# A change to a kernel

A Trainium2 kernel in raw Bass. Each change is traced through the code before it is run; then its result is given, and at the end why.

## The inputs

From the reference program:

~~~python
kernel_name = 'mk_adj_preln_d2_adj_r2_4a18cd'
_drawn_inputs = setup_inputs
def setup_inputs(seed: int=0):
    np.random.seed(seed)
    _w = jnp.asarray
    def _rec_inputs():
        import jax
        import jax.numpy as jnp
        _gk = jax.random.key(seed)
        x = -0.0005207 + 1.001 * jax.random.normal(jax.random.fold_in(_gk, 1), (2048, 256), jnp.float32)
        _w = (1.0 + jnp.arange(2048, dtype=jnp.float32)) ** (-0.5)
        _w = _w / _w.mean()
        _pij = jnp.clip(0.0078125 * _w[:, None] * _w[None, :], 0.0, 1.0)
        _a = jax.random.uniform(jax.random.fold_in(_gk, 2), (2048, 2048)) < _pij
        _af = _a.astype(jnp.float32)
        adj = _af
        return (x, adj)
    x, adj = _rec_inputs()
    def _L0_gnn_setup():
        import jax, jax.numpy as jnp
        import numpy as np
        N = 2048
        INPUT_DIM = 256
        KEY_DIM = 64
        OUT_DIM = 256
        N_HEADS = 8
        IDENTITY_BIAS = 0.01
        MASK_VAL = 1e+16
        def _xavier(key, shape, gain=np.sqrt(2.0)):
            std = gain * np.sqrt(2.0 / (shape[-2] + shape[-1]))
            return jax.random.normal(key, shape, dtype=jnp.float32) * np.float32(std)
        key = jax.random.key(seed)
        kx, ka, kk, kq, kv, ko = jax.random.split(key, 6)
        node_matrix = jax.random.normal(kx, (N, INPUT_DIM), dtype=jnp.float32)
        adjacency_matrix = jax.random.bernoulli(ka, 0.01, (N, N)).astype(jnp.float32)
        Wks = _xavier(kk, (N_HEADS, INPUT_DIM, KEY_DIM))
        Wqs = _xavier(kq, (N_HEADS, INPUT_DIM, KEY_DIM))
        Wvs = _xavier(kv, (N_HEADS, INPUT_DIM, KEY_DIM))
        Wo = _xavier(ko, (N_HEADS, KEY_DIM, OUT_DIM))
        return {'node_matrix': node_matrix, 'adjacency_matrix': adjacency_matrix, 'Wks': Wks, 'Wqs': Wqs, 'Wvs': Wvs, 'Wo': Wo}
    _L0_gnn_all = _L0_gnn_setup()
    _L0_gnn_in = {k: v for k, v in _L0_gnn_all.items() if k in ('Wks', 'Wqs', 'Wvs', 'Wo')}
    del _L0_gnn_all
    def _L1_gnn_setup():
        import jax, jax.numpy as jnp
        import numpy as np
        EPS = 1e-08
        key = jax.random.key(seed)
        k1, k2, k3, k4 = jax.random.split(key, 4)
        N, IN, OUT = (4096, 256, 256)
        x = jax.random.normal(k1, (N, IN), dtype=jnp.float32)
        adj = jax.random.uniform(k2, (N, N), dtype=jnp.float32)
        W = jax.random.normal(k3, (OUT, IN), dtype=jnp.float32) * (1.0 / np.sqrt(IN))
        b = jax.random.normal(k4, (OUT,), dtype=jnp.float32) * 0.01
        return {'x': x, 'adj': adj, 'W': W, 'b': b}
    _L1_gnn_all = _L1_gnn_setup()
    _L1_gnn_in = {k: v for k, v in _L1_gnn_all.items() if k in ('W', 'b')}
    del _L1_gnn_all
    return {'x': x, 'adj': adj, 'L0_gnn_Wks': _L0_gnn_in['Wks'], 'L0_gnn_Wqs': _L0_gnn_in['Wqs'], 'L0_gnn_Wvs': _L0_gnn_in['Wvs'], 'L0_gnn_Wo': _L0_gnn_in['Wo'], 'L1_gnn_W': _L1_gnn_in['W'], 'L1_gnn_b': _L1_gnn_in['b']}
def setup_inputs(seed=0):
    import zlib
    import numpy as np
    out = dict(_drawn_inputs(seed))
    spreads = {}
    factors = {'L1_gnn_b': 8.0}
    for name, (base, spread) in spreads.items():
        noise = np.random.default_rng([zlib.crc32(name.encode()), seed]).standard_normal(out[name].shape)
        drawn = base * np.exp(spread * noise) if base else spread * noise
        out[name] = jnp.asarray(drawn.astype(out[name].dtype))
    for name, factor in factors.items():
        out[name] = (out[name] * factor).astype(out[name].dtype)
    return out
~~~

## The kernel

This version passes the check below. Parts that the changes do not touch are left out, as marked.

~~~python
import concourse.bass as bass
from concourse import mybir
from contextlib import ExitStack
LAG = 3
LAG_BUFS = 4
LEAD = 3
PIECES = (1.3, 1.3, 0.65, 0.65)
AHEAD = (1.3, 7.8, 14.3, 20.8)
SPACING = 0.99
def place_jobs(jobs, steps):
    places, at = [], 0.0
    for _ in range(steps):
        for piece in PIECES:
            at += piece
            places.append(at)
    rest = (at - AHEAD[-1] - 3.0) / (len(jobs) - len(AHEAD)) * SPACING
    out, p = [[] for _ in places], 0
    for n, job in enumerate(jobs):
        want = AHEAD[n] if n < len(AHEAD) else AHEAD[-1] + 3.0 + (n - len(AHEAD)) * rest
        while places[p] < want - 1e-6:
            p += 1
        out[p].append(job)
    return out
def aux_jobs(blocks, tiles_per_block, halves):
    jobs = [("proj", 0), ("proj", 1), ("value", 0)]
    rows = []
    for a in range(blocks * tiles_per_block * halves):
        jobs.append(("max", a))
        if (a + 1) % (2 * tiles_per_block * halves) == 0:
            rows.append((a + 2, (a + 1) // (2 * tiles_per_block * halves) - 1))
        if rows and a == rows[0][0]:
            jobs.append(("crow", rows.pop(0)[1]))
    assert [b for _, b in rows] == [blocks // 2 - 1]
    return jobs
def adj_preln_kernel(nc, x, adj, Wks, Wqs, Wvs, Wo, W1, b1, out):
# ... lines 36 to 38 left out
    ALU = mybir.AluOpType
    ACT = mybir.ActivationFunctionType
    N, D = x.shape
    H, _, KD = Wqs.shape
    P = 128
    NT = N // P
    KT = D // P
    HK = H * KD
    CT = HK // P
    QB = 512
    NB = N // QB
    TB = QB // P
    MP = NT // 2
    ST = NB * MP
    HALF = 1024
    LN_EPS, DEG_EPS = 1e-5, 1e-8
    BIG = float(2 ** 53)
    MASK_STEP, DIAG_EPS = mask_constants()
    WS = 64.0
    VW = 2 * KD + 1
    JOBS = aux_jobs(NB, TB, N // HALF)
    NJ = len(JOBS) + 1
    POS = {job: i for i, job in enumerate(JOBS)}
    CROW_LAST = ("crow", NB // 2 - 1)
    PERIOD = JOBS[:LEAD] + [CROW_LAST] + JOBS[LEAD:]
    def job(h, kind, i):
        if (kind, i) == CROW_LAST:
            return (h + 1) * NJ + (LEAD - 1 if not (isinstance(h, int) and h == H - 1) else -1)
        n = POS[(kind, i)]
        if isinstance(h, int) and h == 0:
            return n
        return h * NJ + n - (n < LEAD)
    at_slot = place_jobs(PERIOD, ST)
    def out_step(t):
        return MP + LAG + 1 + 2 * t
    IN_LOOP = (ST - MP - LAG - 1) // 2
    def out_tile(s):
        t = (s - out_step(0)) // 2
        return t if s >= out_step(0) and s % 2 == out_step(0) % 2 and t < NT else None
    RESTORE = {8: [(0, 0), (0, 1)], 10: [(0, 2), (0, 3)], 20: [(1, 0)], 22: [(1, 1)], 24: [(1, 2)],
               26: [(1, 3)], 28: [(2, 0)], 30: [(2, 1)]}
    RESTORE_LATE = [(2, 2), (2, 3)] + [(3, k) for k in range(NT // TB)]
    def head0_jobs(t):
        first = 0 if t == 3 else 2 * (t - 1)
        jobs = [n for n, (kind, i) in enumerate(JOBS) if kind == "max" and first <= i < 2 * t]
        lo, hi = jobs[0], jobs[-1] + 1
        if JOBS[lo - 1][0] == "crow" and lo > 0:
            lo -= 1
        if JOBS[hi - 1:hi] and t == NT:
            hi = len(JOBS)
        mine = JOBS[lo:hi]
        cut = max(1, len(mine) - 1)
        return mine[:cut], mine[cut:]
    def pool_step(s):
        return s % 2 == 1
    def lo_count(h, s):
        mine = sum(pool_step(k) for k in range(s + 1))
        total = sum(pool_step(k) for k in range(ST))
        return h * (ST - total) + (s + 1 - mine), h * total + mine
    adj_rows = adj.rearrange("(t p) m -> t p m", p=P)
    x_rows = x.rearrange("(t p) d -> p t d", p=P)
    out_rows = out.rearrange("(t p) d -> p t d", p=P)
    mask_dram = nc.dram_tensor("mask_rows", (NT, P, N), bf16, kind="Internal").ap()
    ctx = ExitStack()
    with ctx:
        def sb(name, shape, dt):
            return ctx.enter_context(nc.sbuf_tensor(name, shape, dt))
        def pb(name, shape, dt):
            return ctx.enter_context(nc.psum_tensor(name, shape, dt))
        def sem(name):
            return ctx.enter_context(nc.semaphore(name))
        mask_T = sb("mask_T", [P, NT, N], bf16)
        mask_row = sb("mask_row", [P, 2, N], bf16)
        packs = sb("packs", [P, 2, 4, N], fp16)
        split_hi = sb("split_hi", [P, HALF], fp16)
        split_lo = sb("split_lo", [P, HALF], fp16)
        values = sb("values", [P, 2, NT, VW], fp16)
        hT = sb("hT", [P, 2, KT, N], fp16)
        wqk = sb("wqk", [P, 2, KT, H, 2 * KD], fp16)
        wv = sb("wv", [P, 2, KT, HK], fp16)
        work = sb("work", [P, 6 * 1024], fp32)
        heads_out = sb("heads_out", [P, NT, HK], fp32)
        junk = sb("junk", [P, HALF], bf16)
        id32 = sb("id32", [P, P], fp32)
        id16 = sb("id16", [P, P], fp16)
        idb = sb("idb", [P, P], bf16)
        mask_id = sb("mask_id", [P, P], fp16)
        diag_floor = sb("diag_floor", [P, P], bf16)
        cmax = sb("cmax", [P, 2, NT, N // QB], fp32)
        c16 = sb("c16", [P, 2, NT], fp16)
        o_lo = sb("o_lo", [P, TB, KD], fp32)
        o_sum = sb("o_sum", [P, TB, KD], fp32)
        o_rec = sb("o_rec", [P, TB], fp32)
        stats = sb("stats", [P, NT, 6], fp32)
        mv = sb("mv", [P, NT, 2], fp32)
        ve = sb("ve", [P, NT], fp32)
        root = sb("root", [P, NT], fp32)
        rstd = sb("rstd", [P, NT], fp32)
        newton = sb("newton", [P, NT], fp32)
        shift = sb("shift", [P, NT], fp32)
        deg = sb("deg", [P, NT], fp32)
        deg_root = sb("deg_root", [P, NT], fp32)
        dis = sb("dis", [P, NT], fp32)
        adj_diag = sb("adj_diag", [P, NT], fp32)
        def kA(p): return packs[:, p, 0, :]
        def kB(p): return packs[:, p, 1, :]
        def qA(p): return packs[:, p, 2, :]
        def qB(p): return packs[:, p, 3, :]
        def prob(s): return work[:, 1024 * (s % 2):1024 * (s % 2) + 1024]
        def prob_hi(s): return work[:, 2048 + 512 * (s % LAG_BUFS):2560 + 512 * (s % LAG_BUFS)].bitcast(fp16)
        def prob_lo(s): return work[:, 4096 + 512 * (s % LAG_BUFS):4608 + 512 * (s % LAG_BUFS)].bitcast(fp16)
        x_in = work[:, 0:NT * D].rearrange("p (t d) -> p t d", d=D)
        h_in = x_in
        wqk_in = work[:, NT * D:NT * D + KT * HK * 2].rearrange("p (t h c) -> p t h c", t=KT, h=H)
        NA = 3
        heads_flat = heads_out[:, :, :].rearrange("p t c -> p (t c)")
        rows_in = heads_flat[:, 0:NA * N].rearrange("p (b m) -> p b m", b=NA)
        wv_in = heads_flat[:, NA * N:NA * N + KT * HK].rearrange("p (t c) -> p t c", t=KT)
        NM = 6
        mask_packs = packs[:, 1, :, :].bitcast(bf16)
        def mask_buf(t):
            return mask_packs[:, t % NM, :] if t % NM < 4 else mask_row[:, t % NM - 4, :]
        def masks_stored(eng):
            for i in range(NM):
                eng.wait_ge(mask_stored[i], 16 * len(range(i, NT, NM)))
        late = wqk[:, :, :, :, :].rearrange("p a t h c -> p (a t h c)").bitcast(fp32)
        wo = late[:, 0:CT * D].rearrange("p (c d) -> p c d", d=D)
        w1_in = late[:, CT * D:(CT + KT) * D].rearrange("p (t d) -> p t d", d=D)
        bias = late[:, (CT + KT) * D:(CT + KT + 1) * D]
        w1T = wv[:, :, :, :].rearrange("p a t c -> p (a t c)").bitcast(fp32)[:, 0:KT * D]\
            .rearrange("p (t d) -> p t d", d=D)
        x2 = packs[:, 0, :, :].rearrange("p a n -> p (a n)").bitcast(fp32)\
            .rearrange("p (t d) -> p t d", d=D)
        g_split = hT[:, :, :, :].rearrange("p a b n -> p (a b n)")\
            .rearrange("p (t a d) -> p t a d", a=2, d=D)
        wo_parts = mask_row[:, 0, :].bitcast(fp16).rearrange("p (a c d) -> p a c d", a=2, d=D)
        even_values = values[:, 0, :, :].rearrange("p t c -> p (t c)")
        def o_parts(t): return even_values[:, 2 * HK * (t % 2):2 * HK * (t % 2 + 1)]
        def ot_sb(t): return (split_hi if t % 2 == 0 else split_lo)[:, :]
        def g_f(g): return work[:, 1024 * (g % 2):1024 * (g % 2) + 1024]
        def agg_sb(b): return work[:, 1024 * b + 2048:1024 * b + 3072]
        scores_ps = [pb(f"scores_ps{i}", [P, 2, QB], fp32) for i in range(2)]
        aux_ps = pb("aux_ps", [P, 2, QB], fp32)
        acc_ps = pb("acc_ps", [P, 2, QB], fp32)
        acc = acc_ps[:, :, :].rearrange("p b (j c) -> p (b j) c", c=QB // 2)
        aux_flat = aux_ps[:, :, :].rearrange("p b c -> p (b c)")
        acc_flat = acc_ps[:, :, :].rearrange("p b c -> p (b c)")
        ot_ps = aux_ps[:, 0, :].bitcast(fp16)
        wo_ps = aux_ps[:, 1, 0:D]
        def sc_flat(i): return scores_ps[i % 2][:, :, :].rearrange("p b c -> p (b c)")
        def group_ps(g):
            return (sc_flat(0), sc_flat(1), aux_flat, acc_flat)[g]
        def agg_ps(b):
            return (scores_ps[0], scores_ps[1], aux_ps, acc_ps)[b][:, :, :]
        def y_ps(t):
            return scores_ps[t // 2 % 2][:, t % 2, 0:D]
        def sc_bf(i): return sc_flat(i).bitcast(bf16)
        w_loaded = sem("w_loaded")
        late_loaded = sem("late_loaded")
        x_parts = [sem(f"x_parts{i}") for i in range(4)]
        rows_loaded = [sem(f"rows_loaded{i}") for i in range(NA)]
        mask_loaded = [sem(f"mask_loaded{i}") for i in range(2)]
        mask_stored = [sem(f"mask_stored{i}") for i in range(NM)]
        x_again = sem("x_again")
        out_stored = sem("out_stored")
        consts = sem("consts")
        order_dve = sem("order_dve")
        order_pool = sem("order_pool")
        var_ready = sem("var_ready")
        root_ready = sem("root_ready")
        rstd_ready = sem("rstd_ready")
# ... lines 210 to 218 left out
        maskT_filled = sem("maskT_filled")
        maskT_act = sem("maskT_act")
        maskT_dve = sem("maskT_dve")
        aux_ready = sem("aux_ready")
        aux_done = sem("aux_done")
# ... lines 224 to 253 left out
        NC = 5
        @block.sync
        def _(sp):
# ... lines 257 to 265 left out
            def store_mask(t):
                sp.wait_ge(mask_built, t + 1)
                sp.dma_start(mask_dram[t], mask_buf(t)[:, :]).then_inc(mask_stored[t % NM], 16)
# ... lines 269 to 279 left out
            def mask_rows(h):
                for t in range(NT):
                    if t >= 2:
                        sp.wait_ge(aux_done, 2 * job(h, "max", 2 * t - 3) + 2)
                    elif not (isinstance(h, int) and h == 1):
                        sp.wait_ge(aux_done, 2 * job(h - 1, "max", 2 * (NT + t) - 3) + 2)
                    sp.dma_start(mask_row[:, t % 2, :], mask_dram[t]).then_inc(mask_loaded[t % 2], 16)
# ... lines 287 to 302 left out
        def _(pool):
# ... lines 304 to 310 left out
                            fill=DIAG_EPS, base=0, pattern=[[-1, P]], channel_multiplier=1).then_inc(consts, 1)
            pool.wait_ge(consts, 2)
            g.tensor_copy(id16[:, :], id32[:, :]).then_inc(consts, 1)
            g.tensor_copy(idb[:, :], id32[:, :]).then_inc(consts, 1)
            g.tensor_scalar(mask_id[:, :], id32[:, :], MASK_STEP, None, ALU.mult).then_inc(consts, 1)
            def low_parts(h, last=False):
                for s in range(ST):
                    t = out_tile(s + 1)
                    if last and t is not None:
                        pool.wait_ge(o_hi_ready, t + 1)
                        g.tensor_tensor(o_parts(t)[:, HK:2 * HK], heads_out[:, t, :], o_parts(t)[:, 0:HK],
                                        ALU.subtract).then_inc(o_lo_pool, 1)
                    if pool_step(s):
                        pool.wait_ge(hi_done, h * ST + s + 1)
                        g.tensor_tensor(prob_lo(s), prob(s), prob_hi(s), ALU.subtract).then_inc(lo_pool, 1)
            masks_stored(pool)
            pool.wait_ge(maskT_filled, NT)
            pool.wait_ge(aux_done, 2 * job(0, "max", 2 * NT - 1) + 2)
            g.memset(packs[64:65, 1, 1, :], -1.0).then_inc(order_pool, 1)
            pool.wait_ge(order_pool, 3)
            low_parts(0)
            with pool.Fori(0, (H - 2) // 2) as i:
                low_parts(2 * i + 1)
                low_parts(2 * i + 2)
            low_parts(H - 1, True)
            pool.wait_ge(late_loaded, 48)
            for b in range(NB):
                pool.wait_ge(g_norm, b + 1)
                rows = x2[:, b * TB:(b + 1) * TB, :]
                g.tensor_tensor(rows, rows, bias.rearrange("p (o d) -> p o d", o=1).to_broadcast([P, TB, D]),
                                ALU.add).then_inc(x2b_ready, 1)
        @block.scalar
        def _(act):
            a = nc.scalar
            for half in range(2):
                cols = slice(half * NT // 2, (half + 1) * NT // 2)
                act.wait_ge(var_ready, half + 1)
                a.activation(root[:, cols], ve[:, cols], ACT.Sqrt).then_inc(root_ready, 1)
            def raw_mask(t):
                act.wait_ge(rows_loaded[t % NA], 16 * (t // NA + 1))
                if t >= NM:
                    act.wait_ge(mask_stored[t % NM], 16 * (t // NM))
                    act.wait_ge(maskT_filled, t - NM + 1)
                    act.wait_ge(aux_done, 2 * job(0, "max", 2 * (t - NM) + 1) + 2)
                a.activation(mask_buf(t)[:, :], rows_in[:, t % NA, :], ACT.Copy, scale=BIG, bias=-BIG,
                             accum_out=deg[:, t:t + 1]).then_inc(mask_raw, 1)
            def keep_mask_T(t):
                act.wait_ge(maskT_filled, t + 1)
                a.activation(mask_T[:, 0:MP, t * P:(t + 1) * P],
                             sc_bf(t)[:, 0:HALF].rearrange("p (m q) -> p m q", q=P), ACT.Copy).then_inc(maskT_act, 1)
            for t in range(NT):
                if t % 8 == 0:
                    act.wait_ge(rstd_ready, t // 8 + 1)
                last = a.activation(h_in[:, t, :], x_in[:, t, :], ACT.Relu,
                                    bias=shift[:, t:t + 1], scale=rstd[:, t:t + 1])
                if t % 8 == 7:
                    last.then_inc(norm_done, 1)
            for g in range(2 * KT):
                half, t = g // KT, g % KT
                act.wait_ge(tr_done, g + 1)
                a.activation(hT[:, 0, t, half * HALF:(half + 1) * HALF], group_ps(g), ACT.Copy).then_inc(tr_hi, 1)
                if g == KT - 1:
                    raw_mask(0)
            raw_mask(1)
            for t in range(2, NT + 2):
                if t < NT:
                    raw_mask(t)
                keep_mask_T(t - 2)
            def probabilities(h, first):
                for s in range(ST):
                    n = h * ST + s
                    act.wait_ge(scores_ready, n + 1)
                    if not first or s >= 2:
                        ps = s - 2 if s >= 2 else s - 2 + ST
                        dve_n, pool_n = lo_count(h if s >= 2 else h - 1, ps)
                        if pool_step(ps):
                            act.wait_ge(lo_pool, pool_n)
                        else:
                            act.wait_ge(lo_dve, dve_n)
                    a.activation(prob(s), sc_flat(s), ACT.Exp).then_inc(exp_done, 1)
                    if not first or s >= LAG_BUFS:
                        act.wait_ge(pv_done, n - LAG_BUFS + 1)
                    act.wait_ge(exp_done, n + 1)
                    a.activation(prob_hi(s), prob(s), ACT.Copy).then_inc(hi_done, 1)
            probabilities(0, True)
            with act.Fori(0, (H - 2) // 2) as i:
                probabilities(2 * i + 1, False)
                probabilities(2 * i + 2, False)
            probabilities(H - 1, False)
            def keep_heads_T(t):
                act.wait_ge(ot_filled, t + 1)
                act.wait_ge(wo_done, t - 1)
                a.activation(ot_sb(t), ot_ps, ACT.Copy).then_inc(ot_act, 1)
            def block_roots(n, first, end):
                cols = slice(first * TB, end * TB)
                act.wait_ge(var_ready, 4 + n)
                a.activation(root[:, cols], ve[:, cols], ACT.Sqrt).then_inc(root_ready, 1)
            def normalise(n, b):
                act.wait_ge(rstd_ready, 3 + n)
                if b >= 2:
                    act.wait_ge(g_ready, b - 1)
                for u in range(TB):
                    k = b * TB + u
                    last = a.activation(g_f(b)[:, u * D:(u + 1) * D], x2[:, k, :], ACT.Relu,
                                        bias=shift[:, k:k + 1], scale=rstd[:, k:k + 1])
                last.then_inc(g_norm, 1)
                act.wait_ge(g_norm, b + 1)
                a.activation(g_split[:, b * TB:(b + 1) * TB, 0, :],
                             g_f(b).rearrange("p (t d) -> p t d", d=D), ACT.Copy).then_inc(g_hi, 1)
            act.wait_ge(var_ready, 3)
            a.activation(deg_root[:, :], deg[:, :], ACT.Sqrt).then_inc(root_ready, 1)
# ... lines 422 to 435 left out
            for b in range(NB):
                act.wait_ge(agg_done, b + 1)
                a.activation(agg_sb(b), agg_ps(b).rearrange("p b c -> p (b c)"), ACT.Copy).then_inc(agg_ready, 1)
        @block.vector
        def _(dve):
            v = nc.vector
            chain = {"base": 0, "n": 0}
            def link(ins):
                chain["n"] += 1
                return ins.then_inc(order_dve, 1)
            def settle():
                dve.wait_ge(order_dve, chain["base"] + chain["n"])
            def newton_rsqrt(y, r, value, w):
                link(v.reciprocal(y, r))
                settle()
                link(v.tensor_tensor(w, y, y, ALU.mult))
                settle()
                link(v.tensor_tensor(w, w, value, ALU.mult))
                settle()
                link(v.tensor_scalar(w, w, -0.5, 1.5, ALU.mult, ALU.add))
                settle()
                link(v.tensor_tensor(y, y, w, ALU.mult))
                settle()
# ... lines 459 to 477 left out
            for src, dst, q in ((wqk_in[:, :, :, 0:KD], wqk[:, :, :, :, 0:KD], True),
                                (wqk_in[:, :, :, KD:2 * KD], wqk[:, :, :, :, KD:2 * KD], False),
                                (wv_in, wv[:, :, :, :], False)):
                scale = WS * KD ** -0.5 if q else WS
                for t in range(KT):
                    link(v.tensor_scalar(dst[:, 0, t], src[:, t], scale, None, ALU.mult))
# ... lines 484 to 488 left out
            for g in range(2 * KT):
                half, t = g // KT, g % KT
                cols = slice(half * HALF, (half + 1) * HALF)
                dve.wait_ge(tr_hi, g + 1)
                v.tensor_tensor(hT[:, 1, t, cols], group_ps(g), hT[:, 0, t, cols], ALU.subtract).then_inc(tr_used, 1)
            def drain(h, kind, i, par, in_loop, masks_here=False):
                n = job(h, kind, i)
                if kind == "proj":
                    for c in range(2):
# ... lines 498 to 501 left out
                        v.scalar_tensor_tensor(out=split_lo[:, part], in0=aux_ps[:, c, :], scalar=1.0 / WS,
                                               in1=split_hi[:, part], op0=ALU.mult, op1=ALU.subtract)\
                            .then_inc(aux_done, 1)
                    cols = slice(i * HALF, (i + 1) * HALF)
                    dve.wait_ge(aux_done, 2 * n + 2)
                    if in_loop and i == 0 and not (isinstance(h, int) and h == 1):
                        dve.wait_ge(scores_ready, (h - 1) * ST)
                    v.tensor_copy(kA(par)[0:64, cols], split_hi[64:128, :])
# ... lines 510 to 512 left out
                    v.tensor_copy(qB(par)[0:64, cols], split_hi[0:64, :])
                    v.tensor_copy(kB(par)[0:64, cols], split_lo[64:128, :]).then_inc(packs_ready, 1)
                    dve.wait_ge(packs_ready, 2 * h + i + 1)
                elif kind == "value":
                    vals = values[:, par, :, :]
                    src = aux_flat.rearrange("p (m k) -> p m k", k=KD)
                    if in_loop and not (isinstance(h, int) and h == 1):
                        dve.wait_ge(pv_done, (h - 1) * ST)
                    dve.wait_ge(aux_ready, 2 * n + 2)
                    link(v.tensor_scalar(vals[:, :, KD:2 * KD], src, 1.0 / WS, None, ALU.mult))
                    settle()
                    v.scalar_tensor_tensor(out=vals[:, :, 0:KD], in0=src, scalar=1.0 / WS,
                                           in1=vals[:, :, KD:2 * KD], op0=ALU.mult, op1=ALU.subtract)\
                        .then_inc(aux_done, 2)
                elif kind == "max":
                    t, half = i // 2, i % 2
                    if not masks_here and half == 0:
                        dve.wait_ge(mask_loaded[t % 2], 16 * ((h - 1) * (NT // 2) + t // 2 + 1))
                    rows = mask_buf(t)[:, :] if masks_here else mask_row[:, t % 2, :]
                    for c in range(2):
                        quarter = 2 * half + c
                        dve.wait_ge(aux_ready, 2 * n + 1 + c)
                        if in_loop:
                            dve.sem_inc(max_begun, 1)
                        v.tensor_tensor_reduce(out=junk[:, c * QB:(c + 1) * QB], in0=aux_ps[:, c, :],
                                               in1=rows[:, quarter * QB:(quarter + 1) * QB],
                                               scale=1.0, scalar=-3e38, op0=ALU.add, op1=ALU.max,
                                               accum_out=cmax[:, par, t, quarter:quarter + 1]).then_inc(aux_done, 1)
                    if i % (4 * TB) == 4 * TB - 1:
                        tiles = slice(i // (4 * TB) * 2 * TB, (i // (4 * TB) + 1) * 2 * TB)
                        dve.wait_ge(aux_done, 2 * n + 2)
                        v.tensor_reduce(out=c16[:, par, tiles], in_=cmax[:, par, tiles, :],
                                        axis=mybir.AxisListType.X, op=ALU.max).then_inc(c_ready, 1)
                else:
                    dve.wait_ge(aux_ready, 2 * n + 2)
                    v.tensor_copy(qB(par)[64:65, i * HALF:(i + 1) * HALF], aux_flat[0:1, :]).then_inc(aux_done, 2)
            dve.wait_ge(consts, NC)
            def finish_mask(t):
                blk = mask_buf(t)[:, t * P:(t + 1) * P]
                dve.wait_ge(mask_raw, t + 1)
                if t >= 1:
                    dve.wait_ge(mask_built, t)
                link(v.tensor_tensor_reduce(out=o_sum[:, 0:P // KD, :].rearrange("p t k -> p (t k)"), in0=blk,
                                            in1=id32[:, :], scale=1.0, scalar=0.0, op0=ALU.mult, op1=ALU.add,
                                            accum_out=adj_diag[:, t:t + 1]))
                settle()
                v.tensor_tensor(blk, blk, diag_floor[:, :], ALU.max).then_inc(mask_built, 1)
            def keep_mask_T(t):
                dve.wait_ge(maskT_filled, t + 1)
                v.tensor_copy(mask_T[:, MP:NT, t * P:(t + 1) * P],
                              sc_bf(t)[:, HALF:2 * HALF].rearrange("p (m q) -> p m q", q=P)).then_inc(maskT_dve, 1)
            finish_mask(0)
            for t, (kind, i) in enumerate(JOBS[0:3]):
                finish_mask(t + 1)
                if t >= 1:
                    keep_mask_T(t - 1)
                drain(0, kind, i, 0, False)
            for t in range(3, NT + 1):
                before, after = head0_jobs(t)
                if t + 1 < NT:
                    finish_mask(t + 1)
                for kind, i in before:
                    drain(0, kind, i, 0, False, masks_here=True)
                keep_mask_T(t - 1)
                for kind, i in after:
                    drain(0, kind, i, 0, False, masks_here=True)
            masks_stored(dve)
            def evacuate(h, b):
                settle()
                link(v.reciprocal(o_rec[:, :], acc[:, :, 2 * KD]))
                link(v.tensor_copy(o_lo[:, :, :], acc[:, :, 0:KD]))
                settle()
                v.tensor_tensor(o_sum[:, :, :], acc[:, :, KD:2 * KD], o_lo[:, :, :], ALU.add).then_inc(acc_used, 1)
                dve.wait_ge(acc_used, NB * h + b + 1)
                link(v.tensor_tensor(heads_out[:, b * TB:(b + 1) * TB, bass.ds(h * KD, KD)], o_sum[:, :, :],
                                     o_rec[:, :].rearrange("p (t o) -> p t o", o=1).to_broadcast([P, TB, KD]),
                                     ALU.mult))
            def split_heads(t, both):
                settle()
                if t >= 2:
                    dve.wait_ge(ot_filled, t - 1)
                v.tensor_copy(o_parts(t)[:, 0:HK], heads_out[:, t, :]).then_inc(o_hi_ready, 1)
                if both:
                    dve.wait_ge(o_hi_ready, t + 1)
                    v.tensor_tensor(o_parts(t)[:, HK:2 * HK], heads_out[:, t, :], o_parts(t)[:, 0:HK],
                                    ALU.subtract).then_inc(o_lo_dve, 1)
            def keep_heads_T(t):
                dve.wait_ge(ot_filled, t + 1)
                if t >= 2:
                    dve.wait_ge(wo_done, t - 1)
                v.tensor_copy(ot_sb(t), ot_ps).then_inc(ot_dve, 1)
            def residual(t):
                dve.wait_ge(wo_done, t + 1)
                v.scalar_tensor_tensor(out=x2[:, t, :], in0=wo_ps, scalar=1.0 / WS, in1=x2[:, t, :],
                                       op0=ALU.mult, op1=ALU.add).then_inc(x2_done, 1)
                dve.wait_ge(x2_done, t + 1)
                link(v.bn_stats(stats[:, t, :], x2[:, t, :]))
                settle()
                link(v.bn_aggr(mv[:, t, :], stats[:, t, :]))
            def variances(first, end):
                cols = slice(first * TB, end * TB)
                settle()
                v.tensor_scalar(ve[:, cols], mv[:, cols, 1], LN_EPS, None, ALU.add).then_inc(var_ready, 1)
            def scales(n, first, end):
                cols = slice(first * TB, end * TB)
                dve.wait_ge(root_ready, 4 + n)
                newton_rsqrt(rstd[:, cols], root[:, cols], ve[:, cols], newton[:, cols])
                link(v.scalar_tensor_tensor(out=rstd[:, cols], in0=rstd[:, cols], scalar=0.25, in1=dis[:, cols],
                                            op0=ALU.mult, op1=ALU.mult))
                settle()
                v.scalar_tensor_tensor(out=shift[:, cols], in0=mv[:, cols, 0], scalar=-1.0, in1=rstd[:, cols],
                                       op0=ALU.mult, op1=ALU.mult).then_inc(rstd_ready, 1)
            def low_g(b):
                dve.wait_ge(g_hi, b + 1)
                v.tensor_tensor(g_split[:, b * TB:(b + 1) * TB, 1, :], g_f(b).rearrange("p (t d) -> p t d", d=D),
                                g_split[:, b * TB:(b + 1) * TB, 0, :], ALU.subtract).then_inc(g_ready, 1)
            def restore(b, k):
                if k == 0:
                    dve.wait_ge(scores_ready, (H - 1) * ST + (b + 1) * MP)
                part = mask_T[:, k * TB:(k + 1) * TB, b * QB:(b + 1) * QB]
                link(v.tensor_scalar(part, part, 1.0 / BIG, 1.0, ALU.mult, ALU.add))
                if k == NT // TB - 1:
                    settle()
                    for t in range(b * TB, (b + 1) * TB):
                        blk = mask_T[:, t, t * P:(t + 1) * P]
                        v.scalar_tensor_tensor(out=blk, in0=idb[:, :], scalar=adj_diag[:, t:t + 1], in1=blk,
                                               op0=ALU.mult, op1=ALU.add).then_inc(adjT_ready, 1)
            def last_head(s):
# ... lines 641 to 645 left out
                if s == 7:
# ... lines 647 to 652 left out
                    v.scalar_tensor_tensor(out=lo, in0=flat, scalar=WS, in1=hi, op0=ALU.mult,
                                           op1=ALU.subtract).then_inc(wo_split, 1)
                if s == MP + 3:
                    dve.wait_ge(w1_tr, 1)
                    v.tensor_copy(w1T.rearrange("p a b -> p (a b)"), aux_ps[:, 1, :]).then_inc(w1_used, 1)
                for b, k in RESTORE.get(s, ()):
                    restore(b, k)
            LINKS = 3 * NB + 5
            links0 = chain["n"]
            def period(h, par, first, last):
                if not first:
                    chain["base"], chain["n"] = LINKS * h + (links0 - 3), 0
                def low(hh, st):
                    if not pool_step(st):
                        dve.wait_ge(hi_done, hh * ST + st + 1)
                        v.tensor_tensor(prob_lo(st), prob(st), prob_hi(st), ALU.subtract).then_inc(lo_dve, 1)
                def drains(slot):
                    for kind, i in at_slot[slot]:
                        if (kind, i) == CROW_LAST:
                            drain(h, kind, i, par, True)
                        elif not last:
                            drain(h + 1, kind, i, 1 - par, True)
                for s in range(ST):
# ... lines 676 to 678 left out
                    if s >= 1:
                        low(h, s - 1)
                    if last and out_tile(s + 1) is not None:
                        split_heads(out_tile(s + 1), False)
                    drains(4 * s + 1)
                    drains(4 * s + 2)
                    if last and out_tile(s) is not None:
                        keep_heads_T(out_tile(s))
                    if (s - LAG) % MP == MP - 1 and s >= LAG:
                        dve.wait_ge(pv_done, h * ST + s - LAG + 1)
                        evacuate(h, (s - LAG) // MP)
                    if s == LAG - 1 and not first:
                        dve.wait_ge(pv_done, h * ST)
                        evacuate(h - 1, NB - 1)
                    if last and out_tile(s - 1) is not None:
                        if s == out_step(0) + 1:
                            dve.wait_ge(x_again, 16)
# ... lines 696 to 699 left out
                low(h, ST - 1)
                if not last:
                    want = LINKS - (3 if first else 0)
                    assert chain["n"] - (links0 if first else 0) == want, (chain["n"], want)
            period(0, 0, True, False)
            with dve.Fori(0, (H - 2) // 2) as i:
# ... lines 706 to 744 left out
        def _(pe):
# ... lines 746 to 757 left out
            TERMS = ((0, 0), (1, 0), (0, 1))
            def fill(h, kind, i, par, in_loop):
                n = job(h, kind, i)
                if kind == "max" and i == 0:
                    pe.wait_ge(packs_ready, 2 * h + 2)
                if kind == "crow":
                    pe.wait_ge(c_ready, NB // 2 * h + i + 1)
                def bank(c):
                    if in_loop or n >= 1:
                        pe.wait_ge(aux_done, 2 * n - 1 + c)
                if kind == "proj":
                    for c in range(2):
                        bank(c)
                        if in_loop:
                            pe.sem_inc(proj_begun, 1)
                        cols = slice(i * HALF + c * QB, i * HALF + (c + 1) * QB)
                        steps = [(t, wp, hp) for t in range(KT) for wp, hp in TERMS]
                        for k, (t, wp, hp) in enumerate(steps):
                            weights = wqk[:, wp, t, :, :].rearrange("p h c -> p (h c)")
                            last = m.matmul(aux_ps[:, c, :], weights[:, bass.ds(h * 2 * KD, 2 * KD)],
                                            hT[:, hp, t, cols], start=(k == 0), stop=(k == len(steps) - 1))
                        last.then_inc(aux_ready, 1)
                elif kind == "value":
                    bank(1)
                    for u in range(NT):
                        steps = [(t, wp, hp) for t in range(KT) for wp, hp in TERMS]
                        for k, (t, wp, hp) in enumerate(steps):
                            last = m.matmul(aux_flat[:, u * KD:(u + 1) * KD], hT[:, hp, t, u * P:(u + 1) * P],
                                            wv[:, wp, t, bass.ds(h * KD, KD)],
                                            start=(k == 0), stop=(k == len(steps) - 1))
                    last.then_inc(aux_ready, 2)
                elif kind == "max":
                    t, half = i // 2, i % 2
                    for c in range(2):
                        k0 = half * HALF + c * QB
                        bank(c)
                        m.matmul(aux_ps[:, c, :], qA(par)[:, t * P:(t + 1) * P], kA(par)[:, k0:k0 + QB],
                                 start=True, stop=True).then_inc(aux_ready, 1)
                else:
                    bank(1)
                    for u in range(2 * TB):
                        t = i * 2 * TB + u
                        last = m.matmul(aux_flat[0:1, u * P:(u + 1) * P], c16[:, par, t:t + 1],
                                        id16[:, :], start=True, stop=True)
                    last.then_inc(aux_ready, 2)
            def transpose_mask(t):
                pe.wait_ge(mask_built, t + 1)
                if t >= 2:
                    pe.wait_ge(maskT_act, t - 1)
                    pe.wait_ge(maskT_dve, t - 1)
                for u in range(NT):
                    last = m.transpose(sc_bf(t)[:, u * P:(u + 1) * P], mask_buf(t)[:, u * P:(u + 1) * P],
                                       idb[:, :])
                last.then_inc(maskT_filled, 1)
            for t, (kind, i) in enumerate(JOBS[0:3]):
                transpose_mask(t)
                fill(0, kind, i, 0, False)
            for t in range(3, NT + 1):
                before, after = head0_jobs(t)
                for kind, i in before:
                    fill(0, kind, i, 0, False)
                if t < NT:
                    transpose_mask(t)
                for kind, i in after:
                    fill(0, kind, i, 0, False)
            pe.wait_ge(maskT_act, NT)
            pe.wait_ge(maskT_dve, NT)
            def scores(h, s, par, first, a):
                b, pair = s // MP, s % MP
                if s % (2 * MP) == 0 and a == 0:
                    pe.wait_ge(aux_done, 2 * job(h, "crow", b // 2) + 2)
                if a == 0 and (not first or s >= 2):
                    pe.wait_ge(exp_done, h * ST + s - 1)
                q = slice(b * QB, (b + 1) * QB)
                t = 2 * pair + a
                k = slice(t * P, (t + 1) * P)
                dst = scores_ps[s % 2][:, a, :]
                m.matmul(dst, kA(par)[:, k], qA(par)[:, q], start=True, stop=False)
                m.matmul(dst, kB(par)[0:65, k], qB(par)[0:65, q], start=False, stop=False)
                last = m.matmul(dst, mask_id[:, :], mask_T[:, t, q], start=False, stop=True)
                if a == 1:
                    last.then_inc(scores_ready, 1)
            def weigh(h, s, par, first, a):
                b, pair = s // MP, s % MP
                dve_n, pool_n = lo_count(h, s)
                if a == 0 and pool_step(s):
                    pe.wait_ge(lo_pool, pool_n)
                elif a == 0:
                    pe.wait_ge(lo_dve, dve_n)
                if pair == 0 and a == 0 and not (first and b == 0):
                    pe.wait_ge(acc_used, NB * h + b)
                t = 2 * pair + a
                for u in range(TB):
                    cols = slice(a * QB + u * P, a * QB + (u + 1) * P)
                    m.matmul(acc[:, u, 0:VW], prob_hi(s)[:, cols], values[:, par, t, :],
                             start=(t == 0 and u % 2 == 0), stop=False, skip_group_check=True)
                    last = m.matmul(acc[:, u, KD:VW], prob_lo(s)[:, cols], values[:, par, t, KD:VW],
                                    start=False, stop=(t == NT - 1), skip_group_check=True)
                if a == 1:
                    last.then_inc(pv_done, 1)
            def heads_T_kept(t):
                if t < NT - TB:
                    pe.wait_ge(ot_dve, t + 1)
                else:
                    pe.wait_ge(ot_act, t - (NT - TB) + 1)
            def transpose_w1():
                pe.wait_ge(late_loaded, 48)
                pe.wait_ge(aux_done, 2 * job(H - 1, *CROW_LAST) + 2)
                for t in range(KT):
                    for u in range(KT):
                        last = m.transpose(aux_ps[:, 1, t * D + u * P:t * D + (u + 1) * P],
                                           w1_in[:, u, t * P:(t + 1) * P], id32[:, :])
                last.then_inc(w1_tr, 1)
            def transpose_heads(t):
                if t <= IN_LOOP:
                    pe.wait_ge(o_lo_pool, t + 1)
                else:
                    pe.wait_ge(o_lo_dve, t - IN_LOOP)
                if t == 0:
                    pe.wait_ge(aux_done, 2 * job(H - 1, *CROW_LAST) + 2)
                else:
                    heads_T_kept(t - 1)
                for u in range(2 * CT):
                    last = m.transpose(ot_ps[:, u * P:(u + 1) * P], o_parts(t)[:, u * P:(u + 1) * P], id16[:, :])
                last.then_inc(ot_filled, 1)
            def project_out(t):
                heads_T_kept(t)
                if t == 0:
                    pe.wait_ge(wo_split, 1)
                    pe.wait_ge(w1_used, 1)
                else:
                    pe.wait_ge(x2_done, t)
                steps = [(c, wp, op) for c in range(CT) for wp, op in TERMS]
                for k, (c, wp, op) in enumerate(steps):
                    last = m.matmul(wo_ps, ot_sb(t)[:, op * HK + c * P:op * HK + (c + 1) * P],
                                    wo_parts[:, wp, c, :], start=(k == 0), stop=(k == len(steps) - 1))
                last.then_inc(wo_done, 1)
            def period(h, par, first, last):
                def fills(slot):
                    for kind, i in at_slot[slot]:
                        if (kind, i) == CROW_LAST:
                            fill(h, kind, i, par, True)
                        elif not last:
                            fill(h + 1, kind, i, 1 - par, True)
                for s in range(ST):
                    for a in range(2):
                        scores(h, s, par, first, a)
                        fills(4 * s + a)
                        if last and a == 1 and out_tile(s) is not None:
                            transpose_heads(out_tile(s))
                    for a in range(2):
                        if s >= LAG:
                            weigh(h, s - LAG, par, first, a)
                        elif not first:
                            weigh(h - 1, ST + s - LAG, 1 - par, False, a)
                        fills(4 * s + 2 + a)
                        if last and a == 0 and out_tile(s - 1) is not None:
                            project_out(out_tile(s - 1))
                    if last and s == MP + 1:
                        transpose_w1()
            period(0, 0, True, False)
# ... lines 919 to 929 left out
            def aggregate(b, t):
                for c in range(KT):
                    for part in range(2):
                        last = m.matmul(agg_ps(b)[:, c, :], g_split[:, t, part, c * P:(c + 1) * P],
                                        mask_T[:, t, b * QB:(b + 1) * QB],
                                        start=(t == 0 and part == 0), stop=(t == NT - 1 and part == 1))
                if t == NT - 1:
                    last.then_inc(agg_done, 1)
            def first_blocks(t):
                if t % TB == 0:
                    pe.wait_ge(g_ready, t // TB + 1)
                for b in range(2):
                    aggregate(b, t)
            def transform(b):
                pe.wait_ge(agg_ready, max(b + 1, 2))
                for u in range(TB):
                    if b * TB + u >= 4:
                        pe.wait_ge(y_ready, b * TB + u - 3)
                    for c in range(KT):
                        last = m.matmul(y_ps(b * TB + u),
                                        agg_sb(b)[:, c * QB + u * P:c * QB + (u + 1) * P],
                                        w1T[:, c, :], start=(c == 0), stop=(c == KT - 1))
                    last.then_inc(y_done, 1)
# ... lines 953 to 983 left out
_INS = ['x', 'adj', 'L0_gnn_Wks', 'L0_gnn_Wqs', 'L0_gnn_Wvs', 'L0_gnn_Wo', 'L1_gnn_W', 'L1_gnn_b']
_OUTS = [((2048, 256), 'float32')]
def kernel(**inputs):
# ... lines 987 to 992 left out
    for name in _INS:
        a = _np.ascontiguousarray(inputs[name])
        arrays[f"in_{name}_dram"] = a
        args.append(nc.dram_tensor(f"in_{name}_dram", a.shape, _mybir.dt.from_np(a.dtype), kind="ExternalInput").ap())
    for i, (shape, dtype) in enumerate(_OUTS):
        dt = _mybir.dt.from_np(_np.dtype(dtype))
        args.append(nc.dram_tensor(f"out_{i}_dram", shape, dt, kind="ExternalOutput").ap())
# ... lines 1000 to 1004 left out
~~~

## The check

Each version is built for the chip and then run in the instruction-level simulator with its race detector on. The run must end, and the outputs must be finite and agree with the reference within bounds. A version can fail by a data race, a semaphore race, a deadlock, NaN or inf, wrong values, a read of memory that it has not written, or a refusal by the build. The simulator fills memory that was never written with NaN and refuses most reads of bytes that still belong to an earlier tile.

## Change 1, to the kernel above

~~~diff
--- before.py
+++ after.py
@@ -155,6 +155,7 @@
         rows_in = heads_flat[:, 0:NA * N].rearrange("p (b m) -> p b m", b=NA)
         wv_in = heads_flat[:, NA * N:NA * N + KT * HK].rearrange("p (t c) -> p t c", t=KT)
         NM = 6
+        MA = 12
         mask_packs = packs[:, 1, :, :].bitcast(bf16)
         def mask_buf(t):
             return mask_packs[:, t % NM, :] if t % NM < 4 else mask_row[:, t % NM - 4, :]
@@ -356,8 +357,8 @@
                              accum_out=deg[:, t:t + 1]).then_inc(mask_raw, 1)
             def keep_mask_T(t):
                 act.wait_ge(maskT_filled, t + 1)
-                a.activation(mask_T[:, 0:MP, t * P:(t + 1) * P],
-                             sc_bf(t)[:, 0:HALF].rearrange("p (m q) -> p m q", q=P), ACT.Copy).then_inc(maskT_act, 1)
+                a.activation(mask_T[:, 0:MA, t * P:(t + 1) * P],
+                             sc_bf(t)[:, 0:MA * P].rearrange("p (m q) -> p m q", q=P), ACT.Copy).then_inc(maskT_act, 1)
             for t in range(NT):
                 if t % 8 == 0:
                     act.wait_ge(rstd_ready, t // 8 + 1)
@@ -559,8 +560,8 @@
                 v.tensor_tensor(blk, blk, diag_floor[:, :], ALU.max).then_inc(mask_built, 1)
             def keep_mask_T(t):
                 dve.wait_ge(maskT_filled, t + 1)
-                v.tensor_copy(mask_T[:, MP:NT, t * P:(t + 1) * P],
-                              sc_bf(t)[:, HALF:2 * HALF].rearrange("p (m q) -> p m q", q=P)).then_inc(maskT_dve, 1)
+                v.tensor_copy(mask_T[:, MA:NT, t * P:(t + 1) * P],
+                              sc_bf(t)[:, MA * P:NT * P].rearrange("p (m q) -> p m q", q=P)).then_inc(maskT_dve, 1)
             finish_mask(0)
             for t, (kind, i) in enumerate(JOBS[0:3]):
                 finish_mask(t + 1)
~~~

### Trace

1. Hunks in order.
 - Hunk 1 adds the constant `MA = 12`. No existing `MA` is visible in the printed lines; `MP = NT // 2 = 8` keeps its other uses.
 - Hunk 2, scalar `keep_mask_T(t)`: destination `mask_T[:, 0:12, ...]`, source `sc_bf(t)[:, 0:1536]`, increment `maskT_act`.
 - Hunk 3, vector `keep_mask_T(t)`: destination `mask_T[:, 12:16, ...]`, source `sc_bf(t)[:, 1536:2048]`, increment `maskT_dve`.

2. Shapes. `NT = 16`, `P = 128`. The scalar source is 1536 bf16, rearranged to (12, 128), and the destination is 12 tiles of 128 columns. The vector source is 512 bf16, giving (4, 128), against tiles 12 to 15. Together they cover 0 to 2047 once, with no gap and no overlap in `mask_T`. No value is lost, and nothing unwritten is read: `transpose_mask` writes all sixteen 128-column pieces before `last.then_inc(maskT_filled, 1)`.

3. Operand legality. The outputs are bf16 in SBUF, and the PSUM accesses are reads starting at bytes 0 and 3072, both element-aligned. A scalar read across two banks already occurs in `a.activation(prob(s), sc_flat(s), ACT.Exp)`, and the Trainium skill's advanced-details page says trn2 can read several PSUM banks with one instruction. Legality gives no fault.

4. Release of the PSUM buffer. For `t >= 2`, the PE waits `maskT_act >= t - 1` and `maskT_dve >= t - 1` before rewriting `scores_ps[t % 2]`. At t=2 both need 1, so both copies of tile 0 are complete. At t=9 both need 8, covering tile 7. At t=15 both need 14, covering tile 13. After the loop, both must reach `NT` before scores begin. Moving the split leaves these sufficient, since both engines are always awaited.

5. Which banks does each engine touch? `scores_ps[i]` is `[P, 2, 512]` fp32: 4096 bytes per partition, two banks of 2048 bytes. Viewed as bf16, the first bank is columns 0 to 1023 and the second is 1024 to 2047. Before the change, scalar read bytes 0 to 2047 and vector read 2048 to 4095, one bank each. Afterwards scalar reads bytes 0 to 3071 and vector reads 3072 to 4095. The second bank is now read by both engines, on all 128 partitions and so in all four quadrants.

6. Does anything order the two reads? Scalar waits `act.wait_ge(maskT_filled, t + 1)` and vector waits `dve.wait_ge(maskT_filled, t + 1)`. The same increment releases both. Neither engine is shown waiting on `maskT_act` or `maskT_dve`; the printed waits on those are the PE's.

7. Could surrounding waits order them indirectly? First trips: scalar runs `raw_mask(2)`, then `keep_mask_T(0)`. Vector at t=1 runs `finish_mask(2)`, which waits `mask_raw >= 3`, then `keep_mask_T(0)`. That wait is met by `raw_mask(2)`, just before the scalar copy of tile 0, so it does not cover that copy.
 Middle trip, t=8: vector runs `finish_mask(9)`, waiting `mask_raw >= 10`, then the `before` drains, then `keep_mask_T(7)`. Scalar signals 10 from `raw_mask(9)` and goes on to `keep_mask_T(7)`. The next mask_raw count, 11, follows that scalar copy, but vector awaits it only in `finish_mask(10)`, after the vector copy.
 Last trip, t=16: no finish_mask runs, and scalar's final loop trip is `keep_mask_T(15)` with no raw_mask, while vector drains and then keeps tile 15.
 In the other direction, the scalar copy waits on no completion of vector's copy of the same tile. The drains may separate the two in time on some trips, but that is timing and no semaphore order.

8. Do two reads matter? The Trainium skill's PSUM page states that two engines on the same bank and quadrant at once raise `PSUM_COLLISION`, reads against reads included, even for disjoint columns, and that colliding readers mostly get wrong data. Scalar reaches the second bank after its first 1024 elements, and nothing keeps vector out then. This is an unordered bank conflict.

9. Downstream readers of `mask_T`. Scores wait for both counters at 16. `restore` comes after scores of the last head and works on whole slices, so the ownership boundary at tile 12 does not matter there. No semaphore count changes, so no deadlock or semaphore race appears. The omitted parts of `drain` and `period` are not needed for this finding.

10. Weighing: values, shapes, capacity and counts hold. The single fault is the second bank of each `scores_ps` buffer, read by scalar and vector with no order between them on any of 16 tiles. The remaining doubt is whether the check reports a pair of reads. The forecast is a PSUM bank conflict, found in the mask transposition phase.

Verdict before the run: it fails with a data race (chance of passing: 22 in 100).

### Result

The version failed with a data race.

~~~text
PsumBankConflict: PSUM bank conflict (core 0): DVE READ(scores_ps0) and the earlier Activation READ(scores_ps0) both use PSUM bank 1, partitions 0-31, and nothing orders them: the earlier instruction is Activation instruction #26 and engine DVE is only synchronized with Activation instructions through #25.
Prior Instruction I-781 : ACT Activation wait:S[maskT_filled]>=1 out=[dt.bfloat16@mask_T_set:[[32768, 128], [2048, 12], [1, 128]]] in=[dt.bfloat16@scores_ps0_set:[[2048, 128], [1, 1536]], 0, 1, 0] func=ActivationFunctionType.Copy  update:S[maskT_act]++1
Current Instruction I-2049 : DVE TensorCopy wait:S[maskT_filled]>=1 out=[dt.bfloat16@mask_T_set+24576:[[32768, 128], [2048, 4], [1, 128]]] in=[dt.bfloat16@scores_ps0_set+1536:[[2048, 128], [1, 512]]]  update:S[maskT_dve]++1
~~~

## Trying a fix

Steps 5 to 8 found this fault: the message's bank 1 of scores_ps0 is read by Activation I-781 (1536 columns) and DVE I-2049 (from column 1536), both waiting only `maskT_filled` >= 1. The vector copy must wait for the scalar copy; that keeps `MA = 12`.

~~~diff
--- before.py
+++ after.py
@@ -561,4 +561,5 @@
             def keep_mask_T(t):
                 dve.wait_ge(maskT_filled, t + 1)
+                dve.wait_ge(maskT_act, t + 1)
                 v.tensor_copy(mask_T[:, MA:NT, t * P:(t + 1) * P],
                               sc_bf(t)[:, MA * P:NT * P].rearrange("p (m q) -> p m q", q=P)).then_inc(maskT_dve, 1)
~~~

The wait on `maskT_act` at t + 1 orders the vector read after the scalar read of the same buffer, for all 16 tiles; the PE already awaits both before rewriting it. The risk is a cycle. The scalar copy of tile t needs only `maskT_filled` and earlier `raw_mask` calls, the last of which `finish_mask(t + 2)` has already awaited where it exists, so none appears. Later increments come from the same scalar queue, after the counted ones. Chance of passing: 93 in 100.

The patched version passed the check.

The pass confirms that the new wait orders the two reads without a deadlock; the patched version was not run on a chip. The patch cures the fault and keeps the split of 12 and 4 tiles. The cause's "must wait for the scalar copy" is too narrow: the scalar copy waiting on `maskT_dve` would order the pair too. Given up is any overlap of the two copies of one tile.

## Why change 1 failed

The rule is in the Trainium skill's PSUM page: software has to keep two engines apart on one bank and quadrant, reads and disjoint columns included. Before the change the split at `HALF` fell on the bank edge, so each copy had a bank to itself and needed no order.

On a chip the harm comes when the reads overlap: the page measured an error status and mostly wrong data for colliding reads. How often these two would overlap there was not run.

The trace in hindsight. The forecast was right. Step 5 decided it with the bank arithmetic, and step 6 showed that the two copies share a single release and no mutual wait.

Step 7 holds: its first trip, where `mask_raw >= 3` comes from `raw_mask(2)`, agrees with the message's #25 against #26. The result settles the doubt left in step 10, whether a pair of reads is reported, and the pass of the patched version bears out that the missing order was the fault.

Step 9 is loose on one point: `restore(b, k)` waits for `scores_ready` at `(H - 1) * ST + (b + 1) * MP`, so it follows the last head's scores through block `b`, not all of that head's scores; the finding does not rest on it.

To carry over. When a change moves the column split of a PSUM buffer between two engines that use the same partition quadrants, convert the new boundary to bytes in the viewed dtype and check that it falls on a 2048-byte bank edge, or that a wait orders the two accesses; disjoint columns and read-only access do not make a shared bank and quadrant safe.
